# A change to a kernel

A Trainium2 kernel in raw Bass. Each change is traced through the code before it is run; then its result is given, and at the end why.

## The inputs

From the reference program:

~~~python
kernel_name = 'mk_flamingo_gated_d1_seqx_r4_15c073'
~~~

The reference program's inputs, by name, type and shape:

~~~text
x: float32 [4, 1024, 256]
ctx_1024: float32 [4, 77, 256]
fside_1xSxS2_0: float32 [1, 1024, 77]
g_xattn: float32 [1]
g_ffn: float32 [1]
L0_xattn_W1: float32 [256, 256]
L0_xattn_b1: float32 [256]
L0_xattn_W2: float32 [256, 256]
L0_xattn_b2: float32 [256]
L0_ffn_router_w: float32 [256, 8]
L0_ffn_router_b: float32 [8]
L0_ffn_w1: float32 [8, 256, 2048]
L0_ffn_w2: float32 [8, 1024, 256]
~~~

## The kernel

This version passes the check below. Parts that the changes do not touch are left out, as marked.

~~~python
from contextlib import ExitStack
import concourse.bass as bass
from concourse import mybir
FP32 = mybir.dt.float32
FP32R = mybir.dt.float32r
I32 = mybir.dt.int32
FP16 = mybir.dt.float16
ALU = mybir.AluOpType
ACT = mybir.ActivationFunctionType
AX = mybir.AxisListType
P = 128
def flamingo_block(nc, x, ctx_kv, mask, g_xattn, g_ffn, w1, b1, w2, b2, router_w, router_b, e_w1, e_w2, out):
    B, S, D = x.shape
    KEYS = ctx_kv.shape[1]
    E, _, F2 = e_w1.shape
    F = F2 // 2
    DC = D // P
    NG = S // P
    N = B * S
    NT = N // P
    KB = B * KEYS
    EPS = 1e-5
    SCALE = float(D) ** -0.5
    XW = D + E
    X0 = 2
    XROW = X0 + XW
    KEPT = X0 + D
    ROW = KEPT + 1
    KW = KEYS + E
    MIN_TILES = 3
    PIECES = 3
    PW = F2
    EW = PIECES * PW
    MAXT = NT + MIN_TILES * (E - 1)
    COLS = MAXT + 2
    HALF = 512
    HC = HALF // P
    PARTS = ((0, NG - 1), (NG - 1, NG))
    ROUNDS = ((0, 3), (3, 6), (6, NG))
    UNUSED = (3, 3, 7)
    UNUSED_RANKS = 11
    UNUSED_COLUMNS = (1, 6)
    UNUSED_EARLY = 8
    FIRST = 4
    SHARED = NG - 2
    HALF_B = B // 2
    RES = 4
    RW = D + 1
    assert N <= 4096 and B % 2 == 0 and D == 256
    assert DC == 2 and F == 2 * HALF and (F // P) * D == PW and D * F2 == DC * P * PW
    x_groups = x.rearrange("b (s p) d -> s p b d", p=P)
    mask_groups = mask.rearrange("a (s p) k -> p (a s) k", p=P)
    out_rows = out.rearrange("b s d -> (b s) d")
    rows = nc.dram_tensor("residual_rows", (N, ROW), FP32).ap()
    rows_gate = rows.rearrange("(b s p) c -> b p s c", b=B, p=P)[:, :, :, KEPT:ROW]
    rows_groups = rows.rearrange("(b s p) c -> s p b c", b=B, p=P)
    e_w1_pieces = e_w1.rearrange("e (k p) n -> (e k) p n", p=P)
    e_w2_pieces = e_w2.rearrange("e (c p) n -> e p c n", p=P)
    with ExitStack() as top:
        def buffers(stack, make):
            return lambda name, shape, dt=FP32: stack.enter_context(make(name, shape, dt))
        sb = buffers(top, nc.sbuf_tensor)
        def sem(name):
            return top.enter_context(nc.semaphore(name))
# ... lines 65 to 67 left out
        ident = sb("ident", [P, P])
        tanh_g = sb("tanh_g", [P, 2])
        idx_gather = sb("idx_gather", [P, COLS], I32)
        idx_scatter = sb("idx_scatter", [P, COLS], I32)
        tables = sb("tables", [4, P], I32)
# ... lines 73 to 83 left out
        sb1("x_rest", [P, NG * B * XROW - (NT + B) * (P + COLS) // 2])
        mask_in = sb1("mask_in", [P, NG, KEYS])
        mask_c = sb1("mask_c", [P, 2, B, KEYS])
        bias_c = sb1("bias_c", [P, KB])
        keys_t = sb1("keys_t", [P, DC, B, KW])
        values = sb1("values", [KEYS, B, XW])
        router_c = sb1("router_c", [P, DC, E])
        router_b_all = sb1("router_b_all", [P, E])
# ... lines 92 to 100 left out
        x_t = sb1("x_t", [P, 2, DC, B * P])
        masked = sb1("masked", [P, 2, B, KEYS])
        neg_max = sb1("neg_max", [P, 2, B])
        probs = sb1("probs", [P, 2, B, KEYS])
        prob_sum = sb1("prob_sum", [P, 2, B])
        prob_inv = sb1("prob_inv", [P, 2, B])
        probs_t = sb1("probs_t", [KEYS, 2, B * P])
        logits = sb1("logits", [P, NT, E])
        not_before = sb1("not_before", [P, P], FP16)
# ... lines 110 to 116 left out
        sb0 = buffers(prep, nc.sbuf_tensor)
        ctx_in = sb0("ctx_in", [KEYS, B, D])
        w1_in, w2_in, w2_t = (sb0(name, [P, DC, D]) for name in ("w1_in", "w2_in", "w2_t"))
        m_mean = sb0("m_mean", [P, 2, DC])
# ... lines 121 to 145 left out
        tiles_f = sbr("tiles_f", [P, E])
        bounds = sbr("bounds", [P, E + 1])
        base = sbr("base", [P, NT], FP16)
        column = sbr("column", [P, NT], FP16)
        first_token = sbr("first_token", [P, NT], FP16)
        first_hot = sbr("first_hot", [P, NG, MIN_TILES, B], FP16)
        pos_i = sbr("pos_i", [P, 3, NT], I32)
        pos_f = sbr("pos_f", [P, 2, NT], FP16)
        recip = sbr("recip", [P, NT])
        past_hole = sbr("past_hole", [P, COLS])
        empty = sbr("empty", [P, COLS])
        tab_w = sbr("tab_w", [P, 2, E])
        tab_k = sbr("tab_k", [P, 3])
        tab = sbr("tab", [P, 4])
        ps_xt = [ps1(f"ps_xt{k}", [P, B * P]) for k in range(DC)]
        ps_s = [ps1(f"ps_s{k}", [P, 512]) for k in range(2)]
        ps_p = ps1("ps_p", [P, 512])
        ps_o = [ps1(f"ps_o{k}", [P, 512]) for k in range(3)]
        ps_l = ps_o[2]
        attended = [ps_o[n % 3] for n in range(NT - 1)] + [ps_xt[0]]
        part1.close()
        part2 = ExitStack()
        sb2 = buffers(part2, nc.sbuf_tensor)
        ps2 = buffers(part2, nc.psum_tensor)
        ht_hi = sb2("ht_hi", [P, 2, HALF], FP32R)
        ht_lo = sb2("ht_lo", [P, 2, HALF], FP32R)
        hidden = sb2("hidden", [P, 2, HALF])
        silu = sb2("silu", [P, 2, HALF])
        idx_now = sb2("idx_now", [P, 2], I32)
        x_sorted = sb2("x_sorted", [P, ROW])
        x_norm = sb2("x_norm", [P, D])
        offset = sb2("offset", [P, 1])
        residual = sb2("residual", [P, RES * RW])
        xt_hi = sb2("xt_hi", [P, DC, P], FP32R)
        xt_lo = sb2("xt_lo", [P, DC, P], FP32R)
        out_tile = sb2("out_tile", [P, D])
        out_last = sb2("out_last", [P, D])
        pa = [ps2(f"pa{j}", [P, HALF]) for j in range(2)]
        pg = [ps2(f"pg{j}", [P, HALF]) for j in range(2)]
        ph = [ps2(f"ph{j}", [P, HALF]) for j in range(2)]
        py = ps2("py", [P, HALF])
        px = ps2("px", [P, HALF])
        part2.close()
        w2_loaded = sem("w2_loaded")
        w1_loaded = sem("w1_loaded")
        ctx_loaded = sem("ctx_loaded")
        b_loaded = sem("b_loaded")
        gates_loaded = sem("gates_loaded")
        router_loaded = sem("router_loaded")
        router_b_loaded = sem("router_b_loaded")
        mask_loaded = sem("mask_loaded")
        x_loaded = [sem(f"x_loaded{g}") for g in range(NG)]
        first_stored = sem("first_stored")
        rows_stored = sem("rows_stored")
        piece_loaded = sem("piece_loaded")
        consts_ready = sem("consts_ready")
        tanh_ready = sem("tanh_ready")
        w2t_psum = sem("w2t_psum")
        w2t_ready = sem("w2t_ready")
        ctxt_psum = sem("ctxt_psum")
        ctxt_ready = [sem(f"ctxt_ready{k}") for k in range(DC)]
# ... lines 207 to 219 left out
        keys_ready = sem("keys_ready")
        values_ready = sem("values_ready")
        vr_psum = sem("vr_psum")
        vr_ready = sem("vr_ready")
# ... lines 224 to 243 left out
        attn_psum = sem("attn_psum")
        x_logits_ready = sem("x_logits_ready")
        x1_ready = sem("x1_ready")
        mean2_ready = sem("mean2_ready")
        bias2_ready = sem("bias2_ready")
        half2_ready = sem("half2_ready")
        bn2_ready = sem("bn2_ready")
        mv2_ready = sem("mv2_ready")
        route_step = sem("route_step")
        route_pool = sem("route_pool")
        centered = sem("centered")
        gate_exp = sem("gate_exp")
        onehot_ready = sem("onehot_ready")
        ranks_psum = sem("ranks_psum")
        pos_ready = sem("pos_ready")
        gate_ready = sem("gate_ready")
        iotas_ready = sem("iotas_ready")
        col_ready = sem("col_ready")
        hot_ready = sem("hot_ready")
        logits_ready = sem("logits_ready")
        gate_stored = sem("gate_stored")
        first_token_ready = sem("first_token_ready")
        first_lists_psum = sem("first_lists_psum")
        lists_step = sem("lists_step")
        lists_ready = sem("lists_ready")
        tables_ready = sem("tables_ready")
        w_hi_ready = sem("w_hi_ready")
        w_ready = sem("w_ready")
        idx_now_ready = sem("idx_now_ready")
        gathered = sem("gathered")
        res_ready = sem("res_ready")
        offset_ready = sem("offset_ready")
        xnorm_ready = sem("xnorm_ready")
        xt_psum = sem("xt_psum")
        xhi_ready = sem("xhi_ready")
        xlo_ready = sem("xlo_ready")
        up_psum = [sem(f"up_psum{j}") for j in range(2)]
        silu_ready = [sem(f"silu_ready{j}") for j in range(2)]
        hidden_ready = [sem(f"hidden_ready{j}") for j in range(2)]
        ht_psum = [sem(f"ht_psum{j}") for j in range(2)]
        hhi_ready = [sem(f"hhi_ready{j}") for j in range(2)]
        hlo_ready = [sem(f"hlo_ready{j}") for j in range(2)]
        down_psum = [sem(f"down_psum{j}") for j in range(2)]
        out_ready = sem("out_ready")
        scattered = sem("scattered")
        W_CHUNK = PW // 2
        EARLY = 5
        X_ORDER = (0, 2, 3, 1, 4, 5, 6, 7)
        QUARTERS = 4
        QW = PW // QUARTERS
        N_CHUNK = PIECES * PW // W_CHUNK
        block = top.enter_context(nc.Block())
        @block.sync
        def _(sp):
            sp.dma_start(w2_in[:], w2.rearrange("(c p) d -> p c d", p=P)).then_inc(w2_loaded, 16)
            sp.dma_start(ctx_in[:], ctx_kv.rearrange("b k d -> k b d")).then_inc(ctx_loaded, 16)
            sp.dma_start(w1_in[:], w1.rearrange("(c p) d -> p c d", p=P)).then_inc(w1_loaded, 16)
            for g in range(NG):
                sp.dma_start(x_all[:, g, :, X0:KEPT], x_groups[g]).then_inc(x_loaded[g], 16)
            for k in range(PIECES):
                if k:
# ... lines 305 to 319 left out
            for p in range(PIECES, E * PIECES):
# ... lines 321 to 328 left out
                else:
                    sp.dma_start(at.rearrange("p (c n) -> p c n", n=D), e_w2_pieces[e]).then_inc(piece_loaded, 16)
        @block.gpsimd
        def _(pool):
            step = [0]
            def link(instruction):
                step[0] += 1
                instruction.then_inc(pool_step, 1)
                pool.wait_ge(pool_step, step[0])
            link(nc.gpsimd.memset(ident[:], 0.0))
            nc.gpsimd.affine_select(out=ident[:], in_=ident[:], compare_op=ALU.not_equal, fill=1.0, base=0,
                                    pattern=[[-1, P]], channel_multiplier=1).then_inc(consts_ready, 1)
            nc.gpsimd.memset(mean_of[:], 1.0 / D)
            nc.gpsimd.memset(minus_half[:], -0.5).then_inc(consts_ready, 1)
            nc.gpsimd.memset(restart[:], 1.0)
            link(nc.gpsimd.memset(not_before[:], 0.0))
            nc.gpsimd.memset(restart[:, :, 0], 0.0)
            nc.gpsimd.affine_select(out=not_before[:], in_=not_before[:], compare_op=ALU.is_gt, fill=-1.0, base=0,
                                    pattern=[[1, P]], channel_multiplier=-1)
            nc.gpsimd.memset(ones[:], 1.0)
            nc.gpsimd.iota(part_iota[:], [[0, 1]], base=0, channel_multiplier=1, allow_small_or_imprecise_dtypes=True)
            nc.gpsimd.iota(expert_m8[:], [[1, E]], base=-E, channel_multiplier=0, allow_small_or_imprecise_dtypes=True)
            token_of = token_v[:].rearrange("p (g b) -> p g b", b=B)
            for h in range(2):
                nc.gpsimd.iota(token_of[:, :, h * (B // 2):(h + 1) * (B // 2)], [[P, NG], [S, B // 2]],
                               base=h - (1 - h) * (N // 2), channel_multiplier=1,
                               allow_small_or_imprecise_dtypes=True).then_inc(consts_ready, 1)
            def norm1(first_group, end_group):
                n = (end_group - first_group) * B
                at = slice(first_group, end_group)
                if first_group == 1:
                    pool.wait_ge(square_ready, 1)
                    link(nc.gpsimd.tensor_scalar(var_eps1[:, 1], x_square[:], 1.0 / D, EPS, ALU.mult, ALU.add))
                else:
                    pool.wait_ge(mv1_ready, end_group if end_group == 1 else end_group - 1)
                    link(nc.gpsimd.tensor_scalar(var_eps1[:, at], mv1[:, at, :, 1], EPS, None, ALU.add))
                nc.gpsimd.tensor_tensor(out=rstd1[:, at], in0=var_eps1[:, at],
                                        in1=minus_half[:, 0:n].rearrange("p (g b) -> p g b", b=B),
                                        op=ALU.pow).then_inc(rstd1_ready, end_group - first_group)
            def mask1(g):
                if g == 0:
                    pool.wait_ge(mask_loaded, 16)
                    pool.wait_ge(bias_ready, 1)
                if g >= 2:
                    pool.wait_ge(masked_ready, g - 1)
                nc.gpsimd.tensor_tensor(out=mask_c[:, g % 2], in0=bias_c[:].rearrange("p (b k) -> p b k", b=B),
                                        in1=mask_in[:, g:g + 1, :].to_broadcast([P, B, KEYS]),
                                        op=ALU.add).then_inc(mask_c_ready, 1)
            def norm2(g):
                r = g % 2
                pool.wait_ge(mv2_ready, g + 1)
                if g >= SHARED:
                    pool.wait_ge(half2_ready, g - SHARED + 1)
                link(nc.gpsimd.tensor_scalar(var_eps2[:, r], mv2[:, r, :, 1], EPS, None, ALU.add))
                link(nc.gpsimd.tensor_tensor(out=x_all[:, g, :, 1], in0=var_eps2[:, r], in1=minus_half[:, 0:B], op=ALU.pow))
                link(nc.gpsimd.tensor_tensor(out=logit_tmp[:], in0=x_all[:, g, :, KEPT:XROW],
                                             in1=x_all[:, g, :, 1:2].to_broadcast([P, B, E]), op=ALU.mult))
                if g == 0:
                    pool.wait_ge(router_b_loaded, 16)
                nc.gpsimd.tensor_tensor(out=logits[:, g * B:(g + 1) * B], in0=logit_tmp[:],
                                        in1=router_b_all[:].unsqueeze(1).to_broadcast([P, B, E]),
                                        op=ALU.add).then_inc(logits_ready, 1)
                nc.gpsimd.tensor_tensor(out=x_all[:, g, :, 0], in0=mv2[:, r, :, 0], in1=x_all[:, g, :, 1],
                                        op=ALU.mult).then_inc(rstd2_ready, 1)
            def low0(c):
                pool.wait_ge(w_hi_ready, c + 1)
                at = slice(c * W_CHUNK, (c + 1) * W_CHUNK)
                lo = nc.gpsimd.tensor_tensor(out=w_lo[:, at], in0=staging[:, at], in1=w_hi[:, at].bitcast(FP32),
                                             op=ALU.subtract)
                if c % 2:
                    lo.then_inc(w_ready, 1)
            for g in X_ORDER[:3]:
                norm1(g, g + 1)
            mask1(0)
            mask1(1)
            for g in X_ORDER[3:EARLY]:
                norm1(g, g + 1)
            for i in range(NG + 2):
                if i + 2 < NG:
                    mask1(i + 2)
                if 0 <= i - 2 < NG:
                    norm2(i - 2)
                if i < NG - EARLY:
                    norm1(EARLY + i, EARLY + i + 1)
                if 0 <= i - 1 < N_CHUNK:
                    low0(i - 1)
            pool.wait_ge(first_stored, 16 * FIRST)
            nc.gpsimd.iota(slot_iota[:], [[1, P], [0, B]], base=0, channel_multiplier=0,
                           allow_small_or_imprecise_dtypes=True)
            nc.gpsimd.iota(col_iota[:], [[1, COLS], [0, B]], base=0, channel_multiplier=0,
                           allow_small_or_imprecise_dtypes=True).then_inc(iotas_ready, 1)
            pool.wait_ge(onehot_ready, len(PARTS))
            nc.gpsimd.tensor_tensor(out=first_token[:], in0=token_v[:], in1=onehot[:, 0], op=ALU.mult
                                    ).then_inc(first_token_ready, 1)
            def gather_rows(t, index):
                pool.indirect_dma_start(x_sorted[:], None, rows, bass.IndirectOffsetOnAxis(ap=index, axis=0),
                                        bounds_check=last_row(t), oob_is_err=False).then_inc(gathered, 16)
            def last_row(t):
                return N - 1 if isinstance(t, int) else pool.snap((t >> 6) + (N - 1))
            pool.wait_ge(first_stored, 16 * FIRST)
            pool.wait_ge(rows_stored, 16 * (NG - FIRST))
            pool.wait_ge(gate_stored, 16 * B)
            pool.wait_ge(lists_ready, 1)
            for t in range(3):
                if t:
                    pool.wait_ge(xnorm_ready, t)
                    pool.wait_ge(res_ready, t)
                gather_rows(t, idx_gather[:, t:t + 1])
            pool.wait_ge(lists_ready, 4)
            pool.wait_ge(tables_ready, 1)
            last_tile = pool.value_load(last_sorted[:, 0:1], min_val=E * MIN_TILES - 1, max_val=MAXT - 1)
            total = pool.snap(last_tile + 1)
            def index_copies(t):
                pool.wait_ge(gathered, t * 16 + 32)
                if not (isinstance(t, int) and t == 1):
                    pool.wait_ge(scattered, t * 16 - 16)
                nc.gpsimd.tensor_copy(idx_now[:, 0:1], idx_gather[:, bass.ds(t + 2, 1)]).then_inc(idx_now_ready, 1)
                nc.gpsimd.tensor_copy(idx_now[:, 1:2], idx_scatter[:, bass.ds(t - 1, 1)]).then_inc(idx_now_ready, 1)
                pool.wait_ge(idx_now_ready, t * 2)
            def scatter(t, tile_rows):
                limit = last_row(t)
                pool.wait_ge(out_ready, t + 2)
                pool.indirect_dma_start(out_rows, bass.IndirectOffsetOnAxis(ap=idx_now[:, 1:2], axis=0), tile_rows[:],
                                        None, bounds_check=limit, oob_is_err=False).then_inc(scattered, 16)
            def low_part(t):
                piece = pool.value_load(tile_piece[:, bass.ds(t, 1)], min_val=0, max_val=E * PIECES - 1)
                with pool.If(piece > 0):
                    src = pool.snap((piece % PIECES) * PW)
                    dst = pool.snap(((piece // PIECES) & 1) * EW + src)
                    pool.wait_ge(w_hi_ready, piece + (N_CHUNK - PIECES + 1))
                    for q in range(QUARTERS):
                        lo = nc.gpsimd.tensor_tensor(out=w_lo[:, bass.ds(dst + q * QW, QW)],
                                                     in0=staging[:, bass.ds(src + q * QW, QW)],
                                                     in1=w_hi[:, bass.ds(dst + q * QW, QW)].bitcast(FP32),
                                                     op=ALU.subtract)
                    lo.then_inc(w_ready, 1)
            def tile(t):
                index_copies(t)
                pool.wait_ge(xnorm_ready, t + 2)
                pool.wait_ge(res_ready, t + 2)
                gather_rows(t + 2, idx_now[:, 0:1])
                scatter(t - 1, out_tile)
                low_part(t)
            low_part(0)
            tile(1)
            with pool.Fori(2, total) as t:
                tile(t)
            pool.wait_ge(scattered, last_tile * 16)
            nc.gpsimd.tensor_copy(idx_now[:, 1:2], idx_scatter[:, bass.ds(last_tile, 1)]).then_inc(idx_now_ready, 1)
            pool.wait_ge(idx_now_ready, last_tile * 2 + 1)
            scatter(last_tile, out_last)
            pool.wait_ge(gathered, total * 16 + 32)
            pool.wait_ge(scattered, total * 16)
        @block.scalar
        def _(act):
            with nc.allow_non_contiguous_dma(reason="small vectors"):
                act.dma_start(b1_in[:], b1.rearrange("(c p) -> p c", p=P)).then_inc(b_loaded, 16)
                act.dma_start(b2_in[:], b2.rearrange("(c p) -> p c", p=P)).then_inc(b_loaded, 16)
            act.dma_start(router_in[:], router_w.rearrange("(c p) e -> p c e", p=P)).then_inc(router_loaded, 16)
            act.dma_start(gates_in[:, 0:1], g_xattn.partition_broadcast(P)).then_inc(gates_loaded, 16)
            act.dma_start(gates_in[:, 1:2], g_ffn.partition_broadcast(P)).then_inc(gates_loaded, 16)
            act.dma_start(mask_in[:], mask_groups).then_inc(mask_loaded, 16)
            act.dma_start(router_b_all[:], router_b.partition_broadcast(P)).then_inc(router_b_loaded, 16)
            act.wait_ge(ctxt_psum, 1)
            nc.scalar.copy(ctx_t[:, 0], ps_s[0][:, 0:KB]).then_inc(ctxt_ready[0], 1)
            act.wait_ge(gates_loaded, 32)
            nc.scalar.activation(tanh_g[:], gates_in[:], ACT.Tanh).then_inc(tanh_ready, 1)
            act.wait_ge(ctx_loaded, 16)
            act.wait_ge(tanh_ready, 1)
            nc.scalar.activation(values[:, :, 0:D], ctx_in[:], ACT.Copy, scale=tanh_g[0:KEYS, 0:1]).then_inc(values_ready, 1)
            act.wait_ge(m_psum, 1)
            nc.scalar.copy(m_t[:], ps_p[:].rearrange("p (c d) -> p c d", c=DC)).then_inc(mt_ready, 1)
            act.wait_ge(x_loaded[1], 16)
            for b in range(B):
                last = nc.scalar.activation(x_seen[:, b], x_all[:, 1, b, X0:KEPT], ACT.Copy, accum_out=x_sum[:, 0, b:b + 1])
            last.then_inc(x_sum_step, 1)
            def copy_xt(g):
                act.wait_ge(xt1_psum, g + 1)
                if g >= 2:
                    act.wait_ge(scores_psum, g - 1)
                for k in range(DC):
                    last = nc.scalar.copy(x_t[:, g % 2, k], ps_xt[k][:])
                last.then_inc(xt1_ready, 1)
            act.wait_ge(kp_psum, 1)
            act.wait_ge(bq_step, 1)
            nc.scalar.activation(kp_t[:, 0], ps_o[0][:, 0:KB], ACT.Identity, bias=bq[:, 0:1]).then_inc(kp_ready[0], 1)
            copy_xt(0)
            for dc in range(DC):
                act.wait_ge(keys_psum, dc + 1)
                nc.scalar.mul(keys_t[:, dc, :, 0:KEYS],
                              (ps_p, ps_o[1])[dc][:, 0:KB].rearrange("p (b k) -> p b k", b=B), SCALE).then_inc(keys_ready, 1)
            act.wait_ge(bias_psum, 1)
            nc.scalar.mul(bias_c[:], ps_s[1][:, 0:KB], SCALE).then_inc(bias_ready, 1)
            act.wait_ge(x_sum_step, 1)
            nc.scalar.mul(x_sum[:, 1], x_sum[:, 0], -1.0 / D).then_inc(x_sum_step, 1)
            act.wait_ge(x_sum_step, 2)
            for b in range(B):
                last = nc.scalar.activation(x_seen[:, b], x_all[:, 1, b, X0:KEPT], ACT.Square, bias=x_sum[:, 1, b:b + 1],
                                            accum_out=x_square[:, b:b + 1])
            last.then_inc(square_ready, 1)
            def high0(c):
                if c % 2 == 0:
                    act.wait_ge(piece_loaded, 16 * (c // 2 + 1))
                at = slice(c * W_CHUNK, (c + 1) * W_CHUNK)
                nc.scalar.copy(w_hi[:, at], staging[:, at]).then_inc(w_hi_ready, 1)
            def copy_pt(g):
                act.wait_ge(pt_psum, g + 1)
                if g >= 2:
                    act.wait_ge(attn_psum, B * (g - 1))
                nc.scalar.copy(probs_t[:, g % 2], ps_p[0:KEYS, :]).then_inc(pt_ready, 1)
            def copy_logits(g):
                act.wait_ge(masked_ready, g + 1)
                scored = ps_s[g % 2][:, 0:B * KW].rearrange("p (b k) -> p b k", b=B)
                nc.scalar.copy(x_all[:, g, :, KEPT:XROW], scored[:, :, KEYS:KW]).then_inc(x_logits_ready, 1)
            def softmax(g):
                r = g % 2
                act.wait_ge(max_ready, g + 1)
                if g >= 2:
                    act.wait_ge(pt_psum, g - 1)
                    act.wait_ge(inv_ready, g - 1)
                for b in range(B):
                    last = nc.scalar.activation(probs[:, r, b], masked[:, r, b], ACT.Exp, bias=neg_max[:, r, b:b + 1],
                                                accum_out=prob_sum[:, r, b:b + 1])
                last.then_inc(probs_ready, 1)
# ... lines 553 to 562 left out
            def half_stats(g):
                r = g % 2
                act.wait_ge(rstd2_ready, g - 1)
                for b in range(HALF_B):
                    act.wait_ge(x1_ready, B * g + b + 1)
                    last = nc.scalar.activation((ps_s[0], ps_s[1])[r][:, b * D:(b + 1) * D], x_all[:, g, b, X0:KEPT],
                                                ACT.Copy, scale=1.0 / D, accum_out=mv2[:, r, b, 0:1])
                last.then_inc(mean2_ready, 1)
                act.wait_ge(mean2_ready, g - SHARED + 1)
                nc.scalar.mul(mean_bias[:, r], mv2[:, r, 0:HALF_B, 0], -SCALE).then_inc(bias2_ready, 1)
                act.wait_ge(bias2_ready, g - SHARED + 1)
                for b in range(HALF_B):
                    unread = ps_xt[1][:, b * D:(b + 1) * D] if r else mask_c[:, b].rearrange("p b k -> p (b k)")[:, 0:D]
                    last = nc.scalar.activation(unread, x_all[:, g, b, X0:KEPT], ACT.Square,
                                                bias=mean_bias[:, r, b:b + 1], scale=SCALE, accum_out=mv2[:, r, b, 1:2])
                last.then_inc(half2_ready, 1)
            act.wait_ge(x_logits_ready, NG)
            act.wait_ge(max_ready, NG)
            for g in range(SHARED, NG):
                half_stats(g)
            for part, (first_group, end_group) in enumerate(PARTS):
                at = slice(first_group * B, end_group * B)
                act.wait_ge(centered, part + 1)
                nc.scalar.activation(work_e[:, at], work_b[:, at], ACT.Exp).then_inc(gate_exp, 1)
            def x_high(t):
                act.wait_ge(xt_psum, t + 1)
                nc.scalar.copy(xt_hi[:], px[:, 0:D].rearrange("p (k n) -> p k n", k=DC)).then_inc(xhi_ready, 1)
            act.wait_ge(gate_ready, 1)
            with nc.allow_non_contiguous_dma(reason="one gate per row"):
                for b in range(B // 2, B):
                    act.dma_start(rows_gate[b], gate[:].rearrange("p (s b o) -> p s b o", b=B, o=1)[:, :, b]).then_inc(gate_stored, 16)
            def norm(t):
                act.wait_ge(gathered, t * 16 + 16)
                act.wait_ge(gathered, t * 16 + 16)
                nc.scalar.mul(offset[:], x_sorted[:, 0:1], -1.0).then_inc(offset_ready, 1)
                if not (isinstance(t, int) and t == 0):
                    act.wait_ge(xt_psum, t)
                act.wait_ge(offset_ready, t + 1)
                nc.scalar.activation(x_norm[:], x_sorted[:, X0:KEPT], ACT.Identity, bias=offset[:],
                                     scale=x_sorted[:, 1:2]).then_inc(xnorm_ready, 1)
            def residual_copy(t):
                act.wait_ge(gathered, t * 16 + 16)
                act.wait_ge(gathered, t * 16 + 16)
                nc.scalar.copy(residual[:, bass.ds((t & (RES - 1)) * RW, RW)], x_sorted[:, X0:ROW]).then_inc(res_ready, 1)
            def gate_half(t, j, start):
                act.wait_ge(up_psum[j], t + 1)
                if not start:
                    act.wait_ge(hidden_ready[j], t)
                nc.scalar.activation(silu[:, j], pa[j][:], ACT.Silu).then_inc(silu_ready[j], 1)
            def h_high(t, j, start):
                act.wait_ge(ht_psum[j], t + 1)
                if not start:
                    act.wait_ge(down_psum[j], t + j)
                nc.scalar.copy(ht_hi[:, j], ph[j][:]).then_inc(hhi_ready[j], 1)
            norm(0)
            residual_copy(0)
            x_high(0)
            def tile(t, start):
                gate_half(t, 0, start)
                if start:
                    act.wait_ge(tab_psum, 1)
                    nc.scalar.copy(tables[:], ps_p[0:4, 0:P]).then_inc(tables_ready, 1)
                norm(t + 1)
                residual_copy(t + 1)
                act.wait_ge(up_psum[1], t + 1)
                x_high(t + 1)
                gate_half(t, 1, start)
                if start:
                    act.wait_ge(tables_ready, 1)
                piece = act.value_load(tile_piece[:, bass.ds(t, 1)], min_val=0, max_val=E * PIECES - 1)
                first = act.value_load(tile_first[:, bass.ds(t, 1)], min_val=0, max_val=MAXT)
                h_high(t, 0, start)
                with act.If(piece > 0):
                    slot = ((piece // PIECES) & 1) * EW
                    src = (piece % PIECES) * PW
                    act.wait_ge(down_psum[1], first + 1)
                    act.wait_ge(piece_loaded, (piece + 1) * 16)
                    act.wait_ge(piece_loaded, (piece + 1) * 16)
                    nc.scalar.copy(w_hi[:, bass.ds(slot + src, PW)], staging[:, bass.ds(src, PW)]).then_inc(w_hi_ready, 1)
                h_high(t, 1, start)
            tile(0, True)
            last_tile = act.value_load(last_sorted[:, 0:1], min_val=E * MIN_TILES - 1, max_val=MAXT - 1)
            total = act.snap(last_tile + 1)
            with act.Fori(1, total) as t:
                tile(t, False)
        @block.vector
        def _(dve):
            def stats1(g):
                n = g + 1 if g < 1 else g
                dve.wait_ge(x_loaded[g], 16)
                for b in range(B):
                    last = nc.vector.bn_stats(bn1[:, g, b], x_all[:, g, b, X0:KEPT])
                last.then_inc(bn1_ready, 1)
                dve.wait_ge(bn1_ready, n)
                for b in range(B):
                    last = nc.vector.bn_aggr(mv1[:, g, b], bn1[:, g, b])
                last.then_inc(mv1_ready, 1)
# ... lines 660 to 667 left out
            dve.wait_ge(router_c_ready, 1)
            nc.vector.tensor_copy(keys_t[:, :, :, KEYS:KW],
                                  router_c[:].unsqueeze(2).to_broadcast([P, DC, B, E])).then_inc(keys_ready, 1)
            stats1(0)
# ... lines 672 to 678 left out
            dve.wait_ge(mean_step, 1)
            nc.vector.tensor_scalar(m_mean[:, 1], m_mean[:, 0], 1.0 / D, None, ALU.mult).then_inc(mean_step, 1)
            dve.wait_ge(mean_step, 2)
            nc.vector.tensor_tensor(out=m_c[:], in0=m_wide, in1=m_mean[:, 1].unsqueeze(2).to_broadcast([P, DC, D]),
                                    op=ALU.subtract).then_inc(mc_ready, 1)
            dve.wait_ge(kp_psum, 1)
            nc.vector.tensor_scalar(kp_t[:, 1], ps_s[0][:, 0:KB], bq[:, 1:2], None, ALU.add).then_inc(kp_ready[1], 1)
            stats1(2)
            stats1(3)
            stats1(4)
            def router_values():
                dve.wait_ge(vr_psum, 1)
                nc.vector.tensor_scalar(values[:, :, D:XW], ps_l[0:KEYS, 16:16 + B * E].rearrange("p (b e) -> p b e", b=B),
                                        tanh_g[0:KEYS, 0:1], None, ALU.mult).then_inc(vr_ready, 1)
            def mask_and_max(g):
                r = g % 2
# ... lines 695 to 700 left out
                for b in range(B):
                    last = nc.vector.scalar_tensor_tensor(out=masked[:, r, b], in0=scored[:, b, 0:KEYS],
                                                          scalar=rstd1[:, g, b:b + 1], in1=mask_c[:, r, b],
                                                          op0=ALU.mult, op1=ALU.add)
                last.then_inc(masked_ready, 1)
                dve.wait_ge(masked_ready, g + 1)
                nc.vector.tensor_reduce(neg_max[:, r], masked[:, r], AX.X, ALU.max, negate=True).then_inc(max_ready, 1)
            def invert_sums(g):
                r = g % 2
                dve.wait_ge(probs_ready, g + 1)
                nc.vector.reciprocal(prob_inv[:, r], prob_sum[:, r]).then_inc(inv_ready, 1)
                dve.wait_ge(inv_ready, g + 1)
            def add_attention(g):
                r = g % 2
                dve.wait_ge(x_logits_ready, g + 1)
                for b in range(B):
                    dve.wait_ge(attn_psum, B * g + b + 1)
                    nc.vector.scalar_tensor_tensor(out=x_all[:, g, b, X0:XROW], in0=attended[B * g + b][:, 0:XW],
                                                   scalar=prob_inv[:, r, b:b + 1], in1=x_all[:, g, b, X0:XROW],
                                                   op0=ALU.mult, op1=ALU.add).then_inc(x1_ready, 1)
            def stats2(g):
                r = g % 2
                halves = range(HALF_B if g >= SHARED else 0, B)
                dve.wait_ge(x1_ready, B * (g + 1))
                for b in halves:
                    last = nc.vector.bn_stats(bn2[:, r, b], x_all[:, g, b, X0:KEPT])
                last.then_inc(bn2_ready, 1)
                dve.wait_ge(bn2_ready, g + 1)
# ... lines 729 to 748 left out
            def link(instruction):
                step[0] += 1
                instruction.then_inc(route_step, 1)
                dve.wait_ge(route_step, step[0])
            dve.wait_ge(consts_ready, 4)
            for part, (first_group, end_group) in enumerate(PARTS):
# ... lines 755 to 762 left out
                link(nc.vector.scalar_tensor_tensor(out=work_a[:, at], in0=work_b[:, at], scalar=0.0,
                                                    in1=expert_m8[:].unsqueeze(1).to_broadcast([P, n, E]),
                                                    op0=ALU.is_equal, op1=ALU.mult))
                link(nc.vector.tensor_reduce(first[:, at], work_a[:, at], AX.X, ALU.min))
                nc.vector.tensor_tensor(out=onehot[:, :, at], in0=expert_m8[:].unsqueeze(2).to_broadcast([P, E, n]),
# ... lines 768 to 772 left out
            link(nc.vector.reciprocal(recip[:], best[:]))
            nc.vector.tensor_scalar(gate[:], recip[:], tanh_g[:, 1:2], None, ALU.mult).then_inc(gate_ready, 1)
            nc.vector.memset(bounds[:, 0:1], 0.0)
            cum_et = cum[:].rearrange("p (e t) -> p e t", t=NT)
# ... lines 777 to 779 left out
            link(nc.vector.tensor_tensor_scan(cum[:], restart[:].rearrange("p e t -> p (e t)"), ps_xt[1][:, 0:E * NT],
                                              0.0, ALU.mult, ALU.add))
            link(nc.vector.tensor_tensor(out=wa, in0=cum[:], in1=ps_xt[0][:, 0:E * NT], op=ALU.add))
            link(nc.vector.tensor_tensor(out=wa_et, in0=wa_et, in1=onehot[:], op=ALU.mult))
            with nc.allow_low_precision(reason="one whole number and zeros"):
                link(nc.vector.tensor_reduce(pos_i[:, 0], wa_et.rearrange("p e t -> p t e"), AX.X, ALU.add))
            nc.vector.tensor_scalar(pos_i[:, 1], pos_i[:, 0], 7, None, ALU.arith_shift_right)
            link(nc.vector.tensor_scalar(pos_i[:, 2], pos_i[:, 0], P - 1, None, ALU.bitwise_and))
            nc.vector.tensor_copy(pos_f[:], pos_i[:, 1:3]).then_inc(pos_ready, 1)
            dve.wait_ge(pos_ready, 1)
            def of_groups(table, at, m):
                return table.unsqueeze(1).to_broadcast([P, at.stop - at.start, m, B])
            def of_tokens(v, at, m):
                return v.rearrange("p (g b) -> p g b", b=B)[:, at].unsqueeze(2).to_broadcast([P, at.stop - at.start, m, B])
            dve.wait_ge(iotas_ready, 1)
            dve.wait_ge(first_token_ready, 1)
# ... lines 796 to 798 left out
            link(nc.vector.tensor_tensor(out=first_hot[:], in0=first_hot[:], in1=of_tokens(first_token[:], every, MIN_TILES),
                                         op=ALU.mult))
            dve.wait_ge(first_stored, 16 * FIRST)
            for first_group, end_group in ROUNDS:
                at = slice(first_group, end_group)
                nc.vector.tensor_tensor(out=slot_hot[:, at], in0=of_groups(slot_iota[:], at, P),
                                        in1=of_tokens(pos_f[:, 1], at, P), op=ALU.is_equal).then_inc(hot_ready, 1)
            link(nc.vector.tensor_scalar(counts_i[:], cum_et[:, :, NT - 1], float(P - 1), None, ALU.add))
            link(nc.vector.tensor_scalar(tiles_i[:], counts_i[:], 7, None, ALU.arith_shift_right))
            link(nc.vector.tensor_scalar(tiles_f[:], tiles_i[:], float(MIN_TILES), None, ALU.max))
            link(nc.vector.tensor_tensor_scan(bounds[:, 1:E + 1], restart[:, 0, 1:E + 1], tiles_f[:], 0.0, ALU.mult,
                                              ALU.add))
            def gather_indices(lists, at):
                link(nc.vector.tensor_scalar(past_hole[:, at], lists[:, at], 0.0, None, ALU.is_gt))
                nc.vector.scalar_tensor_tensor(out=idx_gather[:, at], in0=lists[:, at], scalar=float(N // 2),
                                               in1=past_hole[:, at], op0=ALU.add, op1=ALU.subtract
                                               ).then_inc(lists_ready, 1)
            dve.wait_ge(first_lists_psum, 1)
            gather_indices(ps_s[0], slice(0, MIN_TILES))
            link(nc.vector.tensor_tensor(out=wa_et, in0=onehot[:], in1=bounds[:, 0:E].unsqueeze(2).to_broadcast([P, E, NT]),
                                         op=ALU.mult))
            with nc.allow_low_precision(reason="one whole number and zeros"):
                link(nc.vector.tensor_reduce(base[:], wa_et.rearrange("p e t -> p t e"), AX.X, ALU.add))
            link(nc.vector.tensor_tensor(out=column[:], in0=base[:], in1=pos_f[:, 0], op=ALU.add))
            for r, (first_group, end_group) in enumerate(ROUNDS):
# ... lines 824 to 827 left out
                nc.vector.tensor_tensor(out=col_hot[:, at], in0=col_hot[:, at], in1=of_tokens(token_v[:], at, COLS),
                                        op=ALU.mult).then_inc(hot_ready, 1)
            link(nc.vector.tensor_scalar(tab_w[:, 0], bounds[:, 0:E], part_iota[:], None, ALU.is_le))
            link(nc.vector.tensor_tensor(out=tab_w[:, 1], in0=tab_w[:, 0], in1=bounds[:, 0:E], op=ALU.mult))
# ... lines 832 to 840 left out
            nc.vector.scalar_tensor_tensor(out=tab[:, 2:3], in0=tab_k[:, 2:3], scalar=float(E * PIECES),
                                           in1=tab_k[:, 2:3], op0=ALU.is_lt, op1=ALU.mult).then_inc(tab_ready, 1)
            def x_low(t):
                dve.wait_ge(xhi_ready, t + 1)
                nc.vector.tensor_tensor(out=xt_lo[:], in0=px[:, 0:D].rearrange("p (k n) -> p k n", k=DC),
                                        in1=xt_hi[:].bitcast(FP32), op=ALU.subtract).then_inc(xlo_ready, 1)
# ... lines 847 to 849 left out
            nc.vector.tensor_scalar(empty[:], ps_o[1][:, 0:COLS], 0.0, float(N), ALU.is_equal, ALU.mult
                                    ).then_inc(lists_ready, 1)
            dve.wait_ge(lists_ready, 3)
            nc.vector.tensor_tensor(out=idx_scatter[:], in0=idx_gather[:], in1=empty[:], op=ALU.add).then_inc(lists_ready, 1)
            def multiply(t, j, start):
                dve.wait_ge(silu_ready[j], t + 1)
                if not start:
                    dve.wait_ge(ht_psum[j], t)
                nc.vector.tensor_tensor(out=hidden[:, j], in0=pg[j][:], in1=silu[:, j], op=ALU.mult
                                        ).then_inc(hidden_ready[j], 1)
            def h_low(t, j):
                dve.wait_ge(hhi_ready[j], t + 1)
                nc.vector.tensor_tensor(out=ht_lo[:, j], in0=ph[j][:], in1=ht_hi[:, j].bitcast(FP32),
                                        op=ALU.subtract).then_inc(hlo_ready[j], 1)
            def finish(t, tile_rows, down_rows):
                if tile_rows is out_tile and not (isinstance(t, int) and t == 0):
                    dve.wait_ge(scattered, t * 16)
                dve.wait_ge(down_psum[1], t + 2)
                nc.vector.scalar_tensor_tensor(out=tile_rows[:], in0=down_rows[:, 0:D], scalar=residual[:, bass.ds((t & (RES - 1)) * RW + D, 1)],
                                               in1=residual[:, bass.ds((t & (RES - 1)) * RW, D)], op0=ALU.mult,
                                               op1=ALU.add).then_inc(out_ready, 1)
            def tile(t, start):
                multiply(t, 0, start)
                x_low(t + 1)
                multiply(t, 1, start)
                h_low(t, 0)
                if not start:
                    finish(t - 1, out_tile, py)
                h_low(t, 1)
# ... lines 879 to 888 left out
        def _(pe):
            mm = nc.tensor.matmul
            def transpose_tokens(g):
                pe.wait_ge(x_loaded[g], 16)
                if g:
                    pe.wait_ge(xt1_ready, g)
                for k in range(DC):
                    for b in range(B):
                        last = nc.tensor.transpose(ps_xt[k][:, b * P:(b + 1) * P], x_all[:, g, b, X0 + k * P:X0 + (k + 1) * P],
                                                   ident[:])
                last.then_inc(xt1_psum, 1)
# ... lines 900 to 908 left out
            mm(ps_o[1][:, 0:P], ident[:], ident[:], start=True, stop=True)
            pe.wait_ge(ctx_loaded, 16)
            for dc in range(DC):
                for b in range(B):
# ... lines 913 to 960 left out
            def transpose_probs(g):
                pe.wait_ge(probs_ready, g + 1)
                if g:
                    pe.wait_ge(pt_ready, g)
                for b in range(B):
                    last = nc.tensor.transpose(ps_p[0:KEYS, b * P:(b + 1) * P], probs[:, g % 2, b], ident[:])
                last.then_inc(pt_psum, 1)
            def scores(g):
                pe.wait_ge(xt1_ready, g + 1)
                if g >= 2:
                    pe.wait_ge(max_ready, g - 1)
                    pe.wait_ge(x_logits_ready, g - 1)
                for b in range(B):
                    for k in range(DC):
                        last = mm(ps_s[g % 2][:, b * KW:(b + 1) * KW], x_t[:, g % 2, k, b * P:(b + 1) * P],
                                  keys_t[:, k, b], start=k == 0, stop=k == DC - 1)
                last.then_inc(scores_psum, 1)
            def attend(g):
                pe.wait_ge(pt_ready, g + 1)
                for b in range(B):
                    if 3 <= B * g + b < NT - 1:
                        pe.wait_ge(x1_ready, B * g + b - 2)
                    mm(attended[B * g + b][:, 0:XW], probs_t[:, g % 2, b * P:(b + 1) * P], values[:, b], start=True,
                       stop=True).then_inc(attn_psum, 1)
            def router_by_keys():
                for b in range(B):
                    for k in range(DC):
                        last = mm(ps_l[0:KEYS, 16 + b * E:16 + (b + 1) * E], ctx_t[:, k, b * KEYS:(b + 1) * KEYS],
                                  router_c[:, k], start=k == 0, stop=k == DC - 1)
                last.then_inc(vr_psum, 1)
            pe.wait_ge(keys_ready, 3)
            for i in range(NG + 2):
# ... lines 993 to 1000 left out
                if i == 2:
                    pe.wait_ge(values_ready, 1)
                    pe.wait_ge(vr_ready, 1)
                if 0 <= i - 1 < NG:
# ... lines 1005 to 1012 left out
            def unused(n):
                for _ in range(n):
                    mm(ps_o[0][:], w_hi[:, 0:P], w_hi[:, 0:HALF], start=True, stop=True)
            def list_round(r, into, hot):
                first_group, end_group = ROUNDS[r]
                for g in range(first_group, end_group):
                    for b in range(B):
                        last = mm(into, slot_hot[:, g, :, b], hot[:, g, :, b],
                                  start=g == 0 and b == 0, stop=g == NG - 1 and b == B - 1)
                return last
# ... lines 1023 to 1034 left out
            def transpose_x(t):
                pe.wait_ge(xnorm_ready, t + 1)
                for k in range(DC):
                    last = nc.tensor.transpose(px[:, k * P:(k + 1) * P], x_norm[:, k * P:(k + 1) * P], ident[:])
                last.then_inc(xt_psum, 1)
            def up(t, j, slot):
# ... lines 1041 to 1052 left out
                last.then_inc(up_psum[j], 1)
            def transpose_h(t, j, start=False):
                pe.wait_ge(hidden_ready[j], t + 1)
                if j == 0 and not start:
                    pe.wait_ge(hlo_ready[0], t)
                for c in range(HC):
                    last = nc.tensor.transpose(ph[j][:, c * P:(c + 1) * P], hidden[:, j, c * P:(c + 1) * P], ident[:])
                last.then_inc(ht_psum[j], 1)
            def down(t, j, slot, into):
                n = 0
                for c in range(HC):
                    for ht, ws in ((ht_hi, (w_hi, w_lo)), (ht_lo, (w_hi,))):
                        for w in ws:
                            last = mm(into[:, 0:D], ht[:, j, c * P:(c + 1) * P],
                                      w[:, bass.ds(slot + (DC * PW + (j * HC + c) * D), D)],
                                      start=j == 0 and n == 0, stop=j == 1 and n == 3 * HC - 1)
                            n += 1
                last.then_inc(down_psum[j], 1)
# ... lines 1071 to 1074 left out
            pe.wait_ge(w_ready, PIECES)
            pe.wait_ge(lists_ready, 1)
            up(0, 0, 0)
            pe.wait_ge(tab_ready, 1)
# ... lines 1079 to 1113 left out
_INS = ['x', 'ctx_1024', 'fside_1xSxS2_0', 'g_xattn', 'g_ffn', 'L0_xattn_W1', 'L0_xattn_b1', 'L0_xattn_W2',
        'L0_xattn_b2', 'L0_ffn_router_w', 'L0_ffn_router_b', 'L0_ffn_w1', 'L0_ffn_w2']
def kernel(**inputs):
# ... lines 1117 to 1121 left out
    for name in _INS:
        a = np.ascontiguousarray(inputs[name])
        arrays[f"in_{name}"] = a
        args.append(nc.dram_tensor(f"in_{name}", a.shape, mybir.dt.from_np(a.dtype), kind="ExternalInput").ap())
    x = inputs["x"]
    args.append(nc.dram_tensor("out_0", x.shape, mybir.dt.from_np(np.dtype("float32")), kind="ExternalOutput").ap())
# ... lines 1128 to 1131 left out
~~~

## The check

Each version is built for the chip and then run in the instruction-level simulator with its race detector on. The run must end, and the outputs must be finite and agree with the reference within bounds. A version can fail by a data race, a semaphore race, a deadlock, NaN or inf, wrong values, a read of memory that it has not written, or a refusal by the build. The simulator fills memory that was never written with NaN and refuses most reads of bytes that still belong to an earlier tile.

## Change 1, to the kernel above

~~~diff
--- before.py
+++ after.py
@@ -173,6 +173,7 @@
         silu = sb2("silu", [P, 2, HALF])
         idx_now = sb2("idx_now", [P, 2], I32)
         x_sorted = sb2("x_sorted", [P, ROW])
+        x_again = sb2("x_again", [P, ROW])
         x_norm = sb2("x_norm", [P, D])
         offset = sb2("offset", [P, 1])
         residual = sb2("residual", [P, RES * RW])
@@ -271,6 +272,7 @@
         w_ready = sem("w_ready")
         idx_now_ready = sem("idx_now_ready")
         gathered = sem("gathered")
+        again_gathered = sem("again_gathered")
         res_ready = sem("res_ready")
         offset_ready = sem("offset_ready")
         xnorm_ready = sem("xnorm_ready")
@@ -427,11 +429,14 @@
                 return N - 1 if isinstance(t, int) else pool.snap((t >> 6) + (N - 1))
             pool.wait_ge(first_stored, 16 * FIRST)
             pool.wait_ge(rows_stored, 16 * (NG - FIRST))
+            pool.wait_ge(lists_ready, 1)
+            gather_rows(0, idx_gather[:, 0:1])
             pool.wait_ge(gate_stored, 16 * B)
-            pool.wait_ge(lists_ready, 1)
-            for t in range(3):
-                if t:
-                    pool.wait_ge(xnorm_ready, t)
+            pool.indirect_dma_start(x_again[:], None, rows, bass.IndirectOffsetOnAxis(ap=idx_gather[:, 0:1], axis=0),
+                                    bounds_check=last_row(0), oob_is_err=False).then_inc(again_gathered, 16)
+            for t in range(1, 3):
+                pool.wait_ge(xnorm_ready, t)
+                if t > 1:
                     pool.wait_ge(res_ready, t)
                 gather_rows(t, idx_gather[:, t:t + 1])
             pool.wait_ge(lists_ready, 4)
@@ -601,6 +606,11 @@
                 nc.scalar.activation(x_norm[:], x_sorted[:, X0:KEPT], ACT.Identity, bias=offset[:],
                                      scale=x_sorted[:, 1:2]).then_inc(xnorm_ready, 1)
             def residual_copy(t):
+                if isinstance(t, int) and t == 0:
+                    act.wait_ge(again_gathered, 16)
+                    act.wait_ge(again_gathered, 16)
+                    nc.scalar.copy(residual[:, 0:RW], x_again[:, X0:ROW]).then_inc(res_ready, 1)
+                    return
                 act.wait_ge(gathered, t * 16 + 16)
                 act.wait_ge(gathered, t * 16 + 16)
                 nc.scalar.copy(residual[:, bass.ds((t & (RES - 1)) * RW, RW)], x_sorted[:, X0:ROW]).then_inc(res_ready, 1)
@@ -615,8 +625,8 @@
                     act.wait_ge(down_psum[j], t + j)
                 nc.scalar.copy(ht_hi[:, j], ph[j][:]).then_inc(hhi_ready[j], 1)
             norm(0)
+            x_high(0)
             residual_copy(0)
-            x_high(0)
             def tile(t, start):
                 gate_half(t, 0, start)
                 if start:
~~~

### Trace

1. The hunks in order.
 - `x_again`, [P, ROW] fp32, is added to part 2 of SBUF after `x_sorted`. Every later part 2 buffer moves up.
 - Semaphore `again_gathered` is added.
 - On the gpsimd queue, `gather_rows(0, ...)` moves above `pool.wait_ge(gate_stored, 16 * B)`. A second indirect gather fills `x_again` after that wait. The loop becomes t = 1, 2, and the `res_ready` wait at t = 1 is dropped.
 - `residual_copy(0)` now reads `x_again` under `again_gathered`.
 - On the scalar queue `x_high(0)` now precedes `residual_copy(0)`.

2. Buffer space and the moved addresses. ROW = 2 + 256 + 1 = 259, so `x_again` takes 1036 bytes per partition. Part 2 holds 16384 bytes of `ht_hi`, `ht_lo`, `hidden` and `silu`, then about 10.3 KB of smaller buffers, and it reuses part 1 addresses. The total becomes roughly 27.8 KB. Part 1 lists `x_rest`, masks, keys, values, `x_t`, `probs` and more, so the growth is small against it. The exact base is in left-out lines.
 Can a moved buffer hit a part 1 reader that is still live? The first part 2 write is the gather. It follows `first_stored`, `rows_stored` and `lists_ready >= 1`. The stores from `x_all` are then complete, and the Vector routing that consumed the logits has passed. Scores and attention precede those stores through `x1_ready`. The second gather, into `x_again`, comes after the same waits on the gpsimd queue, and the other later part 2 writers follow `gathered` transitively. Nothing printed shows a live old reader.

3. Semaphore `again_gathered`. It has one increment of 16, by one DMA, and its waits ask for 16. No other DMA shares it, so the full 16 means that all data landed. The doubled wait is harmless.

4. Semaphore `gathered`. Gather 0 brings it to 16. Gather 1 is issued after `xnorm_ready >= 1`, and `norm(0)` waits for `gathered >= 16` before it increments that. Gather 1 therefore brings 32, and gather 2 waits for `xnorm_ready` 2, which needs 32. No two increments overlap, so each threshold keeps one meaning.

5. Reuse of `x_sorted` without `res_ready` at t = 1. Who reads `x_sorted` for tile 0? The `offset` multiply reads column 0, and the activation reads columns 1 and X0:KEPT. `residual_copy(0)` no longer reads it. The activation waits for `offset_ready >= 1`, so `xnorm_ready` 1 covers both reads. At t = 2 `res_ready >= 2` comes from the copy of tile 1, after the copy of tile 0 on the strict FIFO of ScalarE. This overwrite is ordered.

6. Progress after the swap on the scalar queue. `norm(0)` yields `xnorm_ready` 1, PE transposes into `px` and raises `xt_psum` to 1, and `x_high(0)` runs. Then `residual_copy(0)` waits for the second gather, which needs `gate_stored` at 16*B. Half of those gate stores are issued on this scalar queue before `norm(0)`, under `gate_ready`. The issuer of the other half is left out, but the baseline needs the same count. Does gather 1 need `residual_copy(0)`? No, only `xnorm_ready` 1. No cycle appears.

7. Readers of `residual` slot 0. `finish(0)` runs in the Vector trip t = 1, after `silu_ready[0] >= 2`. That activation follows `residual_copy(0)` on the scalar queue and completes after it. It also waits for `down_psum[1] >= 2`. The later position of the copy is covered. Slot 0 is next written at t = 4, with the same waits as before. `x_again` is written once and read once.

8. DRAM side of gather 0. `gather_rows` reads from `rows`, whose rows are (N, ROW), into `x_sorted[:]`, [P, ROW]. Each indexed row therefore delivers 259 columns, including column KEPT = 258. `rows_gate` is exactly `[:, :, :, KEPT:ROW]`, column 258, written by `act.dma_start(rows_gate[b], ...)` for b in B/2..B-1, each with `gate_stored` +16. The remaining B/2 increments come from elsewhere.
 What orders gather 0 against those writes? Previously `pool.wait_ge(gate_stored, 16 * B)` preceded it. Now the queue passes only `first_stored`, `rows_stored` and `lists_ready >= 1`.

9. Could `lists_ready >= 1` imply the gate stores? It is incremented by `gather_indices(ps_s[0], slice(0, MIN_TILES))` on Vector, long after `gate_ready` was incremented there. That places the gate computation before the gather. It does not place completion of the gate DMAs, or even their issue on the scalar queue, before it. None of the printed Vector waits between those points names `gate_stored`. The Trainium skill's DMA page ("DMA: Bandwidth & Descriptors") states that nothing orders DMAs across the 16 engines and that the completion semaphore is the ordering available. `rows_stored` and `first_stored` count the row stores, not the gate stores.

10. Does it help that column 258 of `x_sorted` is unused for tile 0? `norm(0)` stops at KEPT, and the residual with its gate comes from `x_again`, gathered after `gate_stored`. The numbers would thus be right whichever gate value gather 0 picks up. The access still happens: gather 0 reads DRAM bytes at column 258 that the gate DMAs write, with no order either way. A row's first 258 columns and its gate are adjacent, but the transfer is not cut at KEPT.

11. Could the early read also count as unwritten memory? Whether the row stores touch column KEPT is in left-out lines, and the gate writes may or may not have landed by then. If nothing has written the column by then, gather 0 reads memory not yet written, which can fail the check too, even though nothing computes on that column of `x_sorted` for tile 0 and gather 1 overwrites it. This is secondary and depends on the schedule, while the missing order exists on every schedule.

12. Weighing. Semaphores, `x_sorted` reuse, `residual` order and progress all hold, and the final values should be right. The one fault is gather 0 reading the gate column of `rows` while the gate stores are unordered with it. The race detector should report a DRAM read against a DRAM write. The remaining doubt is whether it follows the DRAM side of an indirect gather closely enough. The forecast is a data race on `residual_rows`.

Verdict before the run: it fails with a data race (chance of passing: 13 in 100).

### Result

The version failed with a data race.

~~~text
RaceCondition: Single-core race (core 0)
READ(residual_rows) without proper synchronization with prior op WRITE(residual_rows) that updates gate_stored to 16, but this READ only waited on gate_stored >= 0. Both are SDMA packets (numbered per (queue, engine) ring, over the whole run, in the order their producers registered them): prior is packets on HWDGE queue of SP (qSPDynamicHW) engines 0,1,2,3,4,5,6,7,8,9,10,11,12,13,14,15 (#22 on engine 0); current is packet #0 on SWDGE queue 0 (qPoolDynamic) engine 0: different DMA queues, and nothing but a waited semaphore orders packets across queues. Remedy: wait the earlier DMA's semaphore b [cut]
Prior Instruction I-86 :  SP DMACopy wait:S[gate_ready]>=1 out=[dt.float32@residual_rows_set+258:[[259, 128], [33152, 8], [1, 1]]] in=[dt.float32@gate_set:[[32, 128], [4, 8], [1, 1]]] queue=qSPDynamicHW mode=Copy oob_is_err=True cce_op=AluOpType.bypass single_packet=False ant_dge_precooked=True  update:S[gate_stored]+=16
Current Instruction I-318 :  PL DMACopy out=[dt.float32@x_sorted_set:[[259, 128], [1, 259]]] in=[dt.float32@residual_rows_set:[[259, 4096], [1, 259]], dt.int32@idx_gather_set:[[55, 128], [1, 1]], R[Pool_val_4095_316]] queue=qPoolDynamic mode=Copy oob_is_err=False cce_op=AluOpType.bypass single_packet=False ant_dge_precooked=False  update:S[gathered]+=16
~~~

## Trying a fix

Steps 8 to 10 found it: I-318, gather 0, reads all 259 columns, while I-86 writes gates at +258 and `gate_stored` is unwaited. Only column KEPT conflicts, so the early gather must stop there; `x_again` fetches the gate later. The remedy text is cut.

~~~diff
--- before.py
+++ after.py
@@ -431,5 +431,7 @@
             pool.wait_ge(rows_stored, 16 * (NG - FIRST))
             pool.wait_ge(lists_ready, 1)
-            gather_rows(0, idx_gather[:, 0:1])
+            pool.indirect_dma_start(x_sorted[:, 0:KEPT], None, rows[:, 0:KEPT],
+                                    bass.IndirectOffsetOnAxis(ap=idx_gather[:, 0:1], axis=0),
+                                    bounds_check=last_row(0), oob_is_err=False).then_inc(gathered, 16)
             pool.wait_ge(gate_stored, 16 * B)
             pool.indirect_dma_start(x_again[:], None, rows, bass.IndirectOffsetOnAxis(ap=idx_gather[:, 0:1], axis=0),
~~~

Gather 0 now touches columns 0 to 257 only, disjoint from the gates at 258, and `norm(0)` reads no further. The counts of `gathered` are unchanged. The risk is the indirect source: if its row step came from the sliced width 258 instead of the stride 259, wrong rows would arrive, and a detector using whole row spans would still report the race. A pass seems more likely than not. Chance of passing: 68 in 100.

The patched version was refused by the build.

~~~text
AssertionError: indirect_dma_start: the indexed AP [[259, 4096], [1, 258]] (in_ when in_offset is given, out when out_offset is given) must be contiguous. The chip reads each indexed row at base + index * (product of the sizes after the offset axis) and ignores the AP's strides. Index a contiguous view instead, for example flatten the tensor and multiply the indices by the real row stride.
  line 1140, in kernel: flamingo_block(nc, *args)
  line 333, in flamingo_block: @block.gpsimd
  line 433, in _: pool.indirect_dma_start(x_sorted[:, 0:KEPT], None, rows[:, 0:KEPT],
~~~

### A second try, on top of the first

The first try named the right fault, but its patch fell short: the build refused it before any run. The message gives the indexed AP as [[259, 4096], [1, 258]]. The chip steps an index by the product of the sizes after the offset axis, here 258, and ignores the stride 259. A narrower slice of `rows` therefore cannot be indexed, so the gate cannot be skipped while it shares a row with the other 258 columns. The repair has to make those columns contiguous. `residual_rows` becomes (N, KEPT), and the gates get a DRAM tensor of their own, (N, 1), which every gate store reaches through `rows_gate`. Each later tile, and `x_again`, then needs a second gather for column KEPT, with its completion awaited before that column or `idx_now` is reused.

~~~diff
--- before.py
+++ after.py
@@ -52,6 +52,7 @@
     mask_groups = mask.rearrange("a (s p) k -> p (a s) k", p=P)
     out_rows = out.rearrange("b s d -> (b s) d")
-    rows = nc.dram_tensor("residual_rows", (N, ROW), FP32).ap()
-    rows_gate = rows.rearrange("(b s p) c -> b p s c", b=B, p=P)[:, :, :, KEPT:ROW]
+    rows = nc.dram_tensor("residual_rows", (N, KEPT), FP32).ap()
+    gate_rows = nc.dram_tensor("residual_gates", (N, 1), FP32).ap()
+    rows_gate = gate_rows.rearrange("(b s p) c -> b p s c", b=B, p=P)
     rows_groups = rows.rearrange("(b s p) c -> s p b c", b=B, p=P)
     e_w1_pieces = e_w1.rearrange("e (k p) n -> (e k) p n", p=P)
@@ -274,4 +275,5 @@
         gathered = sem("gathered")
         again_gathered = sem("again_gathered")
+        gate_gathered = sem("gate_gathered")
         res_ready = sem("res_ready")
         offset_ready = sem("offset_ready")
@@ -424,6 +426,12 @@
                                     ).then_inc(first_token_ready, 1)
             def gather_rows(t, index):
-                pool.indirect_dma_start(x_sorted[:], None, rows, bass.IndirectOffsetOnAxis(ap=index, axis=0),
-                                        bounds_check=last_row(t), oob_is_err=False).then_inc(gathered, 16)
+                limit = last_row(t)
+                pool.indirect_dma_start(x_sorted[:, 0:KEPT], None, rows, bass.IndirectOffsetOnAxis(ap=index, axis=0),
+                                        bounds_check=limit, oob_is_err=False).then_inc(gathered, 16)
+                if not (isinstance(t, int) and t == 0):
+                    with nc.allow_non_contiguous_dma(reason="one gate per row"):
+                        pool.indirect_dma_start(x_sorted[:, KEPT:ROW], None, gate_rows,
+                                                bass.IndirectOffsetOnAxis(ap=index, axis=0),
+                                                bounds_check=limit, oob_is_err=False).then_inc(gate_gathered, 16)
             def last_row(t):
                 return N - 1 if isinstance(t, int) else pool.snap((t >> 6) + (N - 1))
@@ -431,10 +439,13 @@
             pool.wait_ge(rows_stored, 16 * (NG - FIRST))
             pool.wait_ge(lists_ready, 1)
-            pool.indirect_dma_start(x_sorted[:, 0:KEPT], None, rows[:, 0:KEPT],
+            gather_rows(0, idx_gather[:, 0:1])
+            pool.wait_ge(gate_stored, 16 * B)
+            pool.indirect_dma_start(x_again[:, 0:KEPT], None, rows,
                                     bass.IndirectOffsetOnAxis(ap=idx_gather[:, 0:1], axis=0),
-                                    bounds_check=last_row(0), oob_is_err=False).then_inc(gathered, 16)
-            pool.wait_ge(gate_stored, 16 * B)
-            pool.indirect_dma_start(x_again[:], None, rows, bass.IndirectOffsetOnAxis(ap=idx_gather[:, 0:1], axis=0),
                                     bounds_check=last_row(0), oob_is_err=False).then_inc(again_gathered, 16)
+            with nc.allow_non_contiguous_dma(reason="one gate per row"):
+                pool.indirect_dma_start(x_again[:, KEPT:ROW], None, gate_rows,
+                                        bass.IndirectOffsetOnAxis(ap=idx_gather[:, 0:1], axis=0),
+                                        bounds_check=last_row(0), oob_is_err=False).then_inc(again_gathered, 16)
             for t in range(1, 3):
                 pool.wait_ge(xnorm_ready, t)
@@ -448,4 +459,5 @@
             def index_copies(t):
                 pool.wait_ge(gathered, t * 16 + 32)
+                pool.wait_ge(gate_gathered, t * 16 + 16)
                 if not (isinstance(t, int) and t == 1):
                     pool.wait_ge(scattered, t * 16 - 16)
@@ -486,4 +498,5 @@
             scatter(last_tile, out_last)
             pool.wait_ge(gathered, total * 16 + 32)
+            pool.wait_ge(gate_gathered, total * 16 + 16)
             pool.wait_ge(scattered, total * 16)
         @block.scalar
@@ -610,10 +623,12 @@
             def residual_copy(t):
                 if isinstance(t, int) and t == 0:
-                    act.wait_ge(again_gathered, 16)
-                    act.wait_ge(again_gathered, 16)
+                    act.wait_ge(again_gathered, 32)
+                    act.wait_ge(again_gathered, 32)
                     nc.scalar.copy(residual[:, 0:RW], x_again[:, X0:ROW]).then_inc(res_ready, 1)
                     return
                 act.wait_ge(gathered, t * 16 + 16)
                 act.wait_ge(gathered, t * 16 + 16)
+                act.wait_ge(gate_gathered, t * 16)
+                act.wait_ge(gate_gathered, t * 16)
                 nc.scalar.copy(residual[:, bass.ds((t & (RES - 1)) * RW, RW)], x_sorted[:, X0:ROW]).then_inc(res_ready, 1)
             def gate_half(t, j, start):
~~~

Both indexed views are now contiguous, and gather 0 reads a tensor that no gate store writes. `gathered` keeps its counts. `gate_gathered` reaches 16 * t after tile t, which the copy, `index_copies` and the final wait require. The main risk is the left-out row stores: they must write at most KEPT columns, which is likely since the gates were stored separately. The one-element gathers and the extra waits are smaller risks. Chance of passing: 74 in 100.

The patched version passed the check.

The pass bears out the split. The second try overstated its need: the refusal itself offers another way, a flattened view with the indices multiplied by the real row stride, so a shared row does not by itself rule out leaving the gate out. That way was not tried. The patch cures the fault and keeps the early gather. It gives up one gather per row: each later tile, and `x_again`, needs a second. It rested on left-out lines, for the width of the row stores and for "every gate store reaches through `rows_gate`"; the pass agrees with both. The added `gate_gathered` waits were not tested alone, and the patched version was not run on a chip.

## Why change 1 failed

The rule is in the message and on the DMA page of the Trainium skill: nothing but a waited semaphore orders packets across queues. Before the change, `pool.wait_ge(gate_stored, 16 * B)` stood in front of every gather and protected these reads.

On a chip the read is equally unordered, but the printed code suggests no wrong output, for the reason in step 10. The failing version was not run on a chip.

The trace in hindsight. The forecast was right. Step 8 decided it, and step 9 held in that `lists_ready` does not stand in for `gate_stored`. The message settles the doubt of step 12 whether the detector follows the DRAM side of an indirect gather.

Step 8's "come from elsewhere" rested on left-out lines; I-86 shows that one such store is issued on SP. Step 2 rested partly on an unprinted base address. Step 11 rested on left-out row stores: the patched version passed with `residual_rows` only KEPT columns wide, which agrees with stores that stop before column KEPT.

To carry over. When a DMA is moved above a wait, compare the whole region it transfers, not just the columns used later, with what the awaited stores write; an unused column still makes an unordered access where no other wait orders it.
